# A change to a kernel

A Trainium2 kernel in Tile. Each change is traced through the code before it is run; then its result is given, and at the end why.

## The inputs

The reference program's inputs, by name, type and shape:

~~~text
x: float32 [8, 512, 256]
cond_256: float32 [8, 64]
L0_cond_attn_gamma_w: float32 [256, 64]
L0_cond_attn_beta_w: float32 [256, 64]
L0_cond_W_q: float32 [256, 256]
L0_cond_W_k: float32 [256, 256]
L0_cond_W_v: float32 [256, 256]
L0_cond_W_o: float32 [256, 256]
L0_cond_attn_alpha_w: float32 [256, 64]
L0_cond_ffn_gamma_w: float32 [256, 64]
L0_cond_ffn_beta_w: float32 [256, 64]
L0_cond_gate_w: float32 [1024, 256]
L0_cond_hidden_w: float32 [1024, 256]
L0_cond_out_w: float32 [256, 1024]
L0_cond_out_b: float32 [256]
L0_cond_ffn_alpha_w: float32 [256, 64]
L1_cond_weight: float32 [256]
L1_cond_bias: float32 [256]
L1_cond_lin_w: float32 [256, 64]
L1_cond_lin_b: float32 [256]
~~~

## The kernel

This version passes the check below.

~~~python
from contextlib import ExitStack
import numpy as np
import concourse.bacc as bacc
import concourse.bass as bass
import concourse.tile as tile
from concourse import mybir
from concourse._compat import with_exitstack
from concourse.bass_utils import run_bass_kernel_spmd
from concourse.masks import make_identity
F32 = mybir.dt.float32
F32R = mybir.dt.float32r
I32 = mybir.dt.int32
AF = mybir.ActivationFunctionType
ALU = mybir.AluOpType
AX = mybir.AxisListType
PSUM = bass.MemoryType.PSUM
P = 128
B, L, D = 8, 512, 256
H, DH = 16, 16
DP = 32
VB = 2 * DH + 2
DT = 64
DHID = 4 * D
NC = L // P
NCC = D // P
NF = DHID // P
NCH = 2 * B
L2 = L // 2
HS, KQ = 64, 59
EPS_RMS = 1e-6
EPS_LN = 1e-5
SCALE = 0.25
LEAD = 14
HTB = 4
EB = 5
ORDERED = {mybir.EngineType.PE}
@with_exitstack
def block_kernel(ctx: ExitStack, tc: tile.TileContext, a: dict, out: bass.AP):
    nc = tc.nc
    const = ctx.enter_context(tc.tile_pool(name="const", bufs=1))
    work = ctx.enter_context(tc.tile_pool(name="work", bufs=1))
    small = ctx.enter_context(tc.tile_pool(name="small", bufs=3))
    psum = ctx.enter_context(tc.tile_pool(name="psum", bufs=7, space=PSUM))
    avp = ctx.enter_context(tc.tile_pool(name="avp", bufs=1, space=PSUM))
    def bank(name):
        return psum.tile([P, L], F32, tag="bank", name=name)
    def raw_tile(shape, name):
        return work.tile(shape, F32, tag="hT", name=name, bufs=HTB)
    xn_of, x1_of = {}, {}
    rows_dma = []
    def load(dst, src):
        if rows_dma:
            with tc.issue_after(rows_dma[-1]):
                nc.sync.dma_start(out=dst, in_=src)
        else:
            nc.sync.dma_start(out=dst, in_=src)
    def load_xn(b):
        xn_of[b] = work.tile([P, NC, D], F32, tag="xn", name=f"xn{b}")
        load(xn_of[b], a["x"][b].rearrange("(p c) d -> p c d", c=NC))
    def load_x1(b):
        x1_of[b] = work.tile([P, NC, D], F32, tag="x1", name=f"x1_{b}", bufs=2)
        load(x1_of[b], a["x"][b].rearrange("(p c) d -> p c d", c=NC))
    load_xn(0)
    tT = const.tile([DT + 1, B], F32, name="tT")
    load(tT, a["tT"])
    conda = work.tile([DT + 1, 4 * D], F32, tag="e", name="conda", bufs=EB)
    load(conda, a["condw"][:, : 4 * D])
    condw = const.tile([DT + 1, 3 * D], F32, name="condw")
    wraw = {}
    def load_weight(n):
        wraw[n] = raw_tile([P, NCC, D], f"raw_{n}")
        load(wraw[n], a[n].rearrange("(c p) e -> p c e", p=P))
    for n in ("wq", "wk", "wv"):
        load_weight(n)
    gbT = const.tile([P, 4 * NCC, B], F32, name="gbT")
    NB = 4
    qk2 = [const.tile([P, 2, 2, L], F32R, name=f"qk2_{i}") for i in range(NB)]
    ident = const.tile([P, P], F32, name="ident")
    make_identity(nc, ident)
    for i, t in enumerate(qk2):
        engine = nc.vector if i < 2 else nc.gpsimd
        engine.memset(t[:, 0].bitcast(F32), 0.0)
        engine.memset(t[:, 1].bitcast(F32), 1.0)
    identr = const.tile([P, P], F32R, name="identr")
    nc.vector.tensor_copy(identr, ident)
    vaug = [const.tile([P, NC * H // 2 * VB + 1], F32, name=f"vaug{i}") for i in range(2)]
    for t in vaug:
        nc.gpsimd.memset(t, 1.0)
    def split(hi, lo, src, hi_engine, lo_engine):
        if hi_engine is nc.scalar:
            nc.scalar.copy(hi, src)
        else:
            hi_engine.tensor_copy(hi, src)
        lo_engine.tensor_tensor(lo, src, hi.bitcast(F32), ALU.subtract)
    def products(out, pairs):
        n = len(pairs)
        for i, (lh, ll, rh, rl) in enumerate(pairs):
            nc.tensor.matmul(out, lhsT=lh, rhs=rh, start=(i == 0), stop=False)
            nc.tensor.matmul(out, lhsT=lh, rhs=rl, start=False, stop=False)
            nc.tensor.matmul(out, lhsT=ll, rhs=rh, start=False, stop=(i == n - 1))
    def rsqrt(v, n, tag, engine):
        y = small.tile([P, n], I32, tag=f"y{tag}", name=f"y{tag}")
        t = small.tile([P, n], F32, tag=f"t{tag}", name=f"t{tag}")
        yf = y.bitcast(F32)
        nc.vector.tensor_scalar(y, v.bitcast(I32), -0.5, float(0x5F3759DF), ALU.mult, ALU.add)
        for _ in range(3):
            if engine is nc.vector:
                nc.vector.scalar_tensor_tensor(t, v, -0.5, yf, ALU.mult, ALU.mult)
                nc.vector.tensor_tensor(t, t, yf, ALU.mult)
                nc.vector.scalar_tensor_tensor(yf, t, 1.5, yf, ALU.add, ALU.mult)
            else:
                engine.tensor_tensor(t, v, yf, ALU.mult)
                engine.tensor_tensor(t, t, yf, ALU.mult)
                engine.tensor_scalar(t, t, -0.5, 1.5, ALU.mult, ALU.add)
                engine.tensor_tensor(yf, yf, t, ALU.mult)
        return yf
    def normed(dst, src, n, tag, engine):
        ss = small.tile([P, n], F32, tag=f"ss{tag}", name="ss")
        for c in range(n):
            sq = work.tile([P, D], F32, tag="sq", name="sq", bufs=1)
            nc.scalar.activation(sq, src[:, c, :], AF.Square, accum_out=ss[:, c : c + 1])
        v = small.tile([P, n], F32, tag=f"ms{tag}", name="ms")
        nc.vector.tensor_scalar(v, ss, 1.0 / D, EPS_RMS, ALU.mult, ALU.add)
        r = rsqrt(v, n, tag, engine)
        for c in range(n):
            nc.vector.tensor_scalar(dst[:, c, :], src[:, c, :], r[:, c : c + 1], None, ALU.mult)
    def transposed(xs, hi, lo, b, gb0, name, lo_engine):
        ps = bank(f"ps_t{name}").rearrange("p (k l) -> p k l", k=NCC)
        for cc in range(NCC):
            for c in range(2):
                nc.tensor.transpose(
                    ps[:, cc, c * P : (c + 1) * P], xs[:, c, cc * P : (cc + 1) * P], ident
                )
        for cc in range(NCC):
            gamma = gbT[:, gb0 + cc, b : b + 1]
            beta = gbT[:, gb0 + NCC + cc, b : b + 1]
            xf = work.tile([P, L2], F32, tag="xf", name="xf", bufs=2)
            nc.scalar.activation(xf, ps[:, cc], AF.Identity, bias=beta, scale=gamma)
            split(hi[:, cc], lo[:, cc], xf, nc.vector, lo_engine)
    def condition_rows(ps, b, blocks):
        t = work.tile([DT + 1, P], F32, tag="trep", name=f"trep{b}", bufs=2)
        nc.gpsimd.tensor_copy(t, tT[:, b : b + 1].broadcast_to([DT + 1, P]))
        for k, i in enumerate(blocks):
            nc.tensor.matmul(
                ps[:, k * D : (k + 1) * D],
                lhsT=t,
                rhs=condw[:, i * D : (i + 1) * D],
                start=True,
                stop=True,
            )
    w2p = {}
    def weight_parts(n, hi_engine, lo_engine):
        w2p[n] = tuple(const.tile([P, NCC, D], F32R, name=f"{n}_{i}") for i in "hl")
        split(*w2p[n], wraw.pop(n), hi_engine, lo_engine)
    def conditions():
        ps = bank("ps_gb")
        for i in range(4 * NCC):
            nc.tensor.matmul(
                ps[:, i * B : (i + 1) * B],
                lhsT=conda[:, i * P : (i + 1) * P],
                rhs=tT,
                start=True,
                stop=True,
            )
        nc.scalar.copy(gbT.rearrange("p i b -> p (i b)"), ps[:, : 4 * NCC * B])
    xT_of, stage, al_of = {}, {}, {}
    def parts_tile(name):
        return work.tile([P, 2, NCC, L], F32R, tag="T", name=name)
    def prep_norm(b):
        normed(xn_of[b], xn_of[b], NC, "a", nc.vector if b == 0 else nc.gpsimd)
    def prep_transpose(b, half):
        if half == 0:
            xT_of[b] = parts_tile(f"xT{b}")
        t = xT_of[b][:, :, :, half * L2 : (half + 1) * L2]
        xs = xn_of[b][:, 2 * half : 2 * half + 2]
        engine = nc.vector if b == 0 else nc.gpsimd
        transposed(xs, t[:, 0], t[:, 1], b, 0, f"a{b}_{half}", engine)
    qk_ps = {}
    def prep_qk(n, i, l0=0, l1=L):
        b, c = divmod(n, 2)
        x = xT_of[b]
        wh, wl = w2p[("wq", "wk")[i]]
        if l0 == 0:
            qk_ps[n, i] = bank(f"ps_qk{n}_{i}")
        ps = qk_ps[n, i][:, l0:l1]
        products(
            ps,
            [
                (
                    wh[:, cc, c * P : (c + 1) * P],
                    wl[:, cc, c * P : (c + 1) * P],
                    x[:, 0, cc, l0:l1],
                    x[:, 1, cc, l0:l1],
                )
                for cc in range(NCC)
            ],
        )
        if i == 0 and l0 == 0:
            stage[n] = work.tile([P, 4, L], F32R, tag="qks", name=f"qks{n}")
        t = stage[n][:, :, l0:l1]
        split(t[:, 1 + i], t[:, 3 * i], ps, nc.scalar, nc.vector)
    def qk_rows(g, us=(0, 1)):
        n, gp = divmod(g, 2)
        t = stage[n]
        dst = qk2[g % NB].rearrange("(r f) i u l -> r f i u l", f=4)
        for u in us:
            rows = slice((2 * gp + u) * 2 * DH, (2 * gp + u + 1) * 2 * DH)
            for f, parts in enumerate((t[:, 1:3], t[:, 1::2], t[:, 0::2])):
                d = nc.sync.dma_start(
                    out=dst[:, f, :, u, :].bitcast(F32), in_=parts[rows].bitcast(F32)
                )
        rows_dma.append(d.ins)
    def prep_v(b, half):
        x = xT_of[b]
        wh, wl = w2p["wv"]
        ps = bank(f"ps_v{b}_{half}").rearrange("p (c d) -> p c d", d=D)
        for i in range(2):
            c = slice((2 * half + i) * P, (2 * half + i + 1) * P)
            products(
                ps[:, i, :],
                [
                    (x[:, 0, cc, c], x[:, 1, cc, c], wh[:, cc, :], wl[:, cc, :])
                    for cc in range(NCC)
                ],
            )
        n = NC * H // 2
        dst = vaug[b % 2][:, : n * VB].rearrange("p (g e) -> p g e", e=VB)
        dst = dst[:, half * n // 2 : (half + 1) * n // 2]
        src = ps.rearrange("p c (h j d) -> p (c h) j d", j=2, d=DH)
        for j in range(2):
            nc.scalar.copy(dst[:, :, 3 * j : 3 * j + 2 * DH - 1 : 2], src[:, :, j])
    def prep_alpha(b):
        ps = bank(f"ps_al{b}")
        condition_rows(ps, b, (0,))
        al_of[b] = work.tile([P, D], F32, tag="ala", name=f"ala{b}")
        nc.vector.tensor_copy(al_of[b], ps[:, :D])
    def unit(i):
        g, r = divmod(i, 8)
        return (g, r // 2, r % 2) if g else (g, r % 4, r // 4)
    nmax, nparts = {}, {}
    def max_unit(i):
        g, qc, u = unit(i)
        if i % 8 == 0:
            nmax[g] = small.tile([P, NC, 2, 2], F32, tag="nm", name=f"nm{i}", bufs=2)
        t = qk2[g % NB]
        for j in range(2):
            ps = bank(f"ps_m{i}_{j}")
            rows = slice(j * HS, j * HS + KQ)
            nc.tensor.matmul(
                ps,
                lhsT=t[rows, 0, u, qc * P : (qc + 1) * P],
                rhs=t[rows, 1, u, :],
                start=True,
                stop=True,
            )
            nc.vector.tensor_reduce(
                nmax[g][:, qc, u, j : j + 1], ps, AX.X, ALU.max, negate=True
            )
        if i % 8 == 7 and g > 0:
            max_split(g)
    def max_split(g, us=slice(2)):
        if g not in nparts:
            nparts[g] = small.tile([P, NC, 2, 2, 2], F32R, tag="nhl", name=f"nhl{g}", bufs=2)
        t = nparts[g][:, :, us]
        split(t[..., 0], t[..., 1], nmax[g][:, :, us], nc.vector, nc.vector)
    def max_rows(g, us=(0, 1)):
        t = nparts[g][:, :, us[0] : us[-1] + 1]
        n = 4 * len(us)
        ps = bank(f"ps_mt{g}_{us[0]}").bitcast(F32R)[:n]
        for qc in range(NC):
            nc.tensor.transpose(
                ps[:, qc * P : (qc + 1) * P], t[:, qc].rearrange("p u j t -> p (u j t)"), identr
            )
        m = work.tile([n, L], F32R, tag="mrow", name=f"mrow{g}_{us[0]}")
        nc.scalar.copy(m, ps.bitcast(F32))
        for i in range(2 * len(us)):
            u, j = us[i // 2], i % 2
            r = j * HS + KQ
            d = nc.sync.dma_start(
                out=qk2[g % NB][r : r + 5 : 4, 0, u, :].bitcast(F32),
                in_=m[2 * i : 2 * i + 2].bitcast(F32),
            )
        rows_dma.append(d.ins)
    es = {}
    def score_unit(i):
        g, kc, u = unit(i)
        t = qk2[g % NB]
        e = work.tile([P, 2, L], F32, tag="e", name=f"e{i}", bufs=EB)
        for j in range(2):
            ps = bank(f"ps_s{i}_{j}")
            rows = slice(j * HS, (j + 1) * HS)
            nc.tensor.matmul(
                ps,
                lhsT=t[rows, 1, u, kc * P : (kc + 1) * P],
                rhs=t[rows, 0, u, :],
                start=True,
                stop=True,
            )
            nc.scalar.activation(e[:, j, :], ps, AF.Exp, scale=SCALE)
        es[g, kc, u] = e
    avs, ovs, ods = {}, {}, {}
    def values(g, kc, us=(1, 0)):
        b, i = divmod(g, 4)
        if g not in avs:
            avs[g] = avp.tile([P, L], F32, tag="av", name=f"av{g}")
        for u in us:
            e = es.pop((g, kc, u))
            for j in (1, 0):
                h = 2 * u + j
                v = (kc * H // 2 + 2 * i + u) * VB + 3 * j
                nc.tensor.matmul(
                    avs[g][h * DP : (h + 1) * DP, :],
                    lhsT=vaug[b % 2][:, v : v + DP],
                    rhs=e[:, j, :],
                    start=(kc == 0),
                    stop=(kc == NC - 1),
                )
        if kc < NC - 1 or 1 not in us:
            return
        sb = work.tile([P, L], F32, tag="avsb", name=f"avsb{g}")
        nc.scalar.copy(sb, avs.pop(g))
        c, gp = divmod(i, 2)
        if gp == 0:
            ovs[b, c] = work.tile([P, L], F32, tag="ov", name=f"ov{b}_{c}", bufs=2)
        if i == 0:
            ods[b] = work.tile([H, L], F32, tag="od", name=f"od{b}")
        nc.sync.dma_start(out=ovs[b, c][gp * HS : (gp + 1) * HS, :], in_=sb[0::2, :])
        for j in range(2):
            r = 4 * i + j
            first = (1, DP + 29)[j]
            nc.sync.dma_start(out=ods[b][r : r + 3 : 2, :], in_=sb[first :: 2 * DP, :])
    rhl, rrow, o_of = {}, {}, {}
    def denominators(b):
        od = ods.pop(b)
        ps = bank(f"ps_d{b}")[:, : NC * H]
        for c in range(NC):
            nc.tensor.transpose(
                ps[:, c * H : (c + 1) * H], od[:, c * P : (c + 1) * P], ident[:H, :H]
            )
        r = small.tile([P, NC, H], F32, tag="rec", name="rec", bufs=1)
        nc.vector.reciprocal(r, ps.rearrange("p (c h) -> p c h", h=H))
        t = small.tile([P, NC, 2, H], F32R, tag="rhl", name="rhl", bufs=1)
        split(t[:, :, 0], t[:, :, 1], r, nc.vector, nc.vector)
        rhl[b] = t
    def denominator_rows(b):
        t = rhl.pop(b)
        ps = bank(f"ps_dr{b}").bitcast(F32R)[: 2 * H]
        for c in range(NC):
            nc.tensor.transpose(
                ps[:, c * P : (c + 1) * P], t[:, c].rearrange("p t h -> p (t h)"), identr
            )
        rrow[b] = work.tile([2 * H, L], F32R, tag="rrow", name=f"rrow{b}")
        nc.scalar.copy(rrow[b], ps.bitcast(F32))
    def normalized(b, c):
        if c == 0:
            o_of[b] = parts_tile(f"o{b}")
        ov = ovs.pop((b, c))
        ps = bank(f"ps_n{b}_{c}")
        nc.tensor.matmul(ps, lhsT=selr[:, c, :], rhs=rrow[b], start=True, stop=True)
        nc.vector.tensor_tensor(ov, ov, ps, ALU.mult)
        split(o_of[b][:, 0, c], o_of[b][:, 1, c], ov, nc.scalar, nc.gpsimd)
    def attention_out(b, half):
        o = o_of[b]
        wh, wl = w2p["wo"]
        ps = bank(f"ps_ao{b}_{half}").rearrange("p (c d) -> p c d", d=D)
        for i in range(2):
            c = slice((2 * half + i) * P, (2 * half + i + 1) * P)
            products(
                ps[:, i, :],
                [(o[:, 0, k, c], o[:, 1, k, c], wh[:, k, :], wl[:, k, :]) for k in range(NCC)],
            )
        t = work.tile([P, 2, D], F32, tag="t", name=f"ao{b}_{half}", bufs=2)
        nc.vector.tensor_tensor(
            t, ps, al_of[b].unsqueeze(1).broadcast_to([P, 2, D]), ALU.mult
        )
        two = x1_of[b][:, 2 * half : 2 * half + 2, :]
        nc.gpsimd.tensor_tensor(two, t, two, ALU.add)
    rows = const.tile([P, 2, D], F32, name="rows")
    w2 = const.tile([P, D], F32, name="w2")
    wgh = [const.tile([P, NF, 2, NCC, P], F32R, name=f"wgh_{i}") for i in "hl"]
    wout = [const.tile([P, NF, D], F32R, name=f"wout_{i}") for i in "hl"]
    ob = const.tile([2 * DP, D], F32R, name="ob")
    one2 = const.tile([2 * DP, P], F32R, name="one2")
    selr = const.tile([2 * H, 2, P], F32R, name="selr")
    def load_rows():
        for i, n in enumerate(("weight", "bias")):
            load(rows[:, i, :], a[n].partition_broadcast(P))
        nc.gpsimd.tensor_tensor(w2, rows[:, 0, :], rows[:, 0, :], ALU.mult)
        raw = raw_tile([2 * DP, D], "raw_ob")
        load(raw, a["out_b"].partition_broadcast(2 * DP))
        nc.vector.tensor_copy(ob, raw)
        nc.vector.tensor_tensor(ob[DP:], raw[DP:], ob[DP:].bitcast(F32), ALU.subtract)
        nc.gpsimd.memset(one2.bitcast(F32), 0.0)
        for r in (0, DP):
            nc.gpsimd.memset(one2[r : r + 1].bitcast(F32), 1.0)
        sel = raw_tile([2 * H, 2, P], "sel")
        load(sel, a["sel"])
        nc.gpsimd.tensor_copy(selr, sel)
    def load_wo():
        load_weight("wo")
        weight_parts("wo", nc.scalar, nc.gpsimd)
    def load_wgh(f):
        raw = raw_tile([P, 2, NCC, P], f"rawg{f}")
        load(raw, a["wgh"][f])
        split(wgh[0][:, f], wgh[1][:, f], raw, nc.scalar, nc.gpsimd)
    def load_wout(f):
        raw = raw_tile([P, 2, D], f"rawo{f}")
        load(raw, a["wout"][f : f + 2].rearrange("f p d -> p f d"))
        split(wout[0][:, f : f + 2], wout[1][:, f : f + 2], raw, nc.scalar, nc.gpsimd)
    alf, shf, xs_of, fT, hTs, accs = {}, {}, {}, {}, {}, {}
    def ffn_rows(b):
        ps = bank(f"ps_fa{b}")
        condition_rows(ps, b, (1, 2))
        al = work.tile([P, D], F32, tag="alf", name=f"alf{b}")
        sh = work.tile([P, D], F32, tag="shf", name=f"shf{b}")
        nc.vector.tensor_copy(al, ps[:, :D])
        nc.scalar.activation(sh, ps[:, D:], AF.Tanh)
        nc.gpsimd.tensor_tensor(sh, sh, rows[:, 1, :], ALU.add)
        nc.gpsimd.tensor_tensor(sh, sh, rows[:, 0, :], ALU.mult)
        nc.gpsimd.tensor_tensor(sh, sh, rows[:, 1, :], ALU.add)
        alf[b], shf[b] = al, sh
    def ffn_norm(b, half):
        xs = work.tile([P, 2, D], F32, tag="xs", name=f"xs{b}_{half}")
        normed(xs, x1_of[b][:, 2 * half : 2 * half + 2], 2, "f", nc.gpsimd)
        xs_of[b, half] = xs
    def ffn_transpose(b, half):
        t = work.tile([P, 2, NCC, L2], F32R, tag="fT", name=f"fT{b}_{half}", bufs=2)
        transposed(xs_of.pop((b, half)), t[:, 0], t[:, 1], b, 2 * NCC, f"f{b}_{half}", nc.gpsimd)
        fT[b, half] = t
    def hidden(b, half, f):
        x = fT[b, half]
        ps = bank(f"ps_h{b}_{half}_{f}").rearrange("p (i l) -> p i l", i=2)
        for i in range(2):
            products(
                ps[:, i],
                [
                    (wgh[0][:, f, i, cc], wgh[1][:, f, i, cc], x[:, 0, cc], x[:, 1, cc])
                    for cc in range(NCC)
                ],
            )
        h = work.tile([P, L2], F32, tag="h", name=f"h{b}_{half}_{f}", bufs=2)
        nc.scalar.activation(h, ps[:, 0], AF.Tanh, scale=0.5)
        nc.vector.scalar_tensor_tensor(h, h, 1.0, ps[:, 0], ALU.add, ALU.mult)
        nc.vector.scalar_tensor_tensor(h, h, 0.5, ps[:, 1], ALU.mult, ALU.mult)
        t = work.tile([P, 2, L2], F32R, tag="hT", name=f"hT{b}_{half}_{f}", bufs=HTB)
        split(t[:, 0], t[:, 1], h, nc.scalar, nc.gpsimd)
        hTs[b, half, f] = t
    def ffn_out(b, half, f):
        if f == 0:
            accs[b, half] = bank(f"ps_y{b}_{half}").rearrange("p (c d) -> p c d", d=D)
            nc.tensor.matmul(
                accs[b, half],
                lhsT=one2,
                rhs=ob.unsqueeze(1).broadcast_to([2 * DP, 2, D]),
                start=True,
                stop=False,
            )
        ps, t = accs[b, half], hTs.pop((b, half, f))
        for c in range(2):
            for i, j in ((0, 0), (0, 1), (1, 0)):
                nc.tensor.matmul(
                    ps[:, c, :],
                    lhsT=t[:, i, c * P : (c + 1) * P],
                    rhs=wout[j][:, f, :],
                    start=False,
                    stop=(f == NF - 1 and c == 1 and i == 1),
                )
    def finish(b, half):
        n = 2
        x2 = x1_of[b][:, 2 * half : 2 * half + 2, :]
        t = work.tile([P, 2, D], F32, tag="t", name=f"t{b}_{half}", bufs=2)
        nc.vector.tensor_tensor(
            t, accs.pop((b, half)), alf[b].unsqueeze(1).broadcast_to([P, n, D]), ALU.mult
        )
        nc.vector.tensor_tensor(x2, t, x2, ALU.add)
        st = small.tile([P, n, 6], F32, tag="st", name="st")
        mv = small.tile([P, n, 2], F32, tag="mv", name="mv")
        for i in range(n):
            nc.vector.bn_stats(st[:, i, :], x2[:, i, :])
            nc.vector.bn_aggr(mv[:, i, :], st[:, i, :])
        v = small.tile([P, n], F32, tag="v", name="v")
        nc.vector.tensor_scalar(v, mv[:, :, 1], EPS_LN, None, ALU.add)
        r = rsqrt(v, n, "l", nc.vector)
        for i in range(n):
            nc.vector.tensor_scalar(
                x2[:, i, :], x2[:, i, :], mv[:, i, 0:1], r[:, i : i + 1], ALU.subtract, ALU.mult
            )
        engine = nc.vector if b == B - 1 else nc.gpsimd
        nc.vector.tensor_tensor(x2, x2, w2.unsqueeze(1).broadcast_to([P, n, D]), ALU.mult)
        engine.tensor_tensor(x2, x2, shf[b].unsqueeze(1).broadcast_to([P, n, D]), ALU.add)
        nc.sync.dma_start(
            out=out[b].rearrange("(p c) d -> p c d", c=NC)[:, 2 * half : 2 * half + 2, :], in_=x2
        )
    plan = {}
    def at(t, f, *args):
        plan.setdefault(t, []).append((f, args))
    UB = 32
    for b in range(B):
        t = UB * (b - 1)
        if b > 0:
            if b > 1:
                at(t - 12, load_xn, b)
            at(max(t, 4), prep_norm, b)
            for half in range(2):
                at(t + 11 + half, prep_transpose, b, half)
                at(t + 13 + half, prep_qk, 2 * b, half)
                at(t + 16 + half, prep_v, b, half)
                at(t + 26 + half, prep_qk, 2 * b + 1, half)
            at(t + 14, qk_rows, 4 * b)
            at(t + 17, qk_rows, 4 * b + 1)
            at(t + 27, qk_rows, 4 * b + 2)
            at(t + 33, qk_rows, 4 * b + 3)
        at(t + UB + 18, load_x1, b)
        at(t + UB + 20, prep_alpha, b)
        t = UB * (b + 1)
        at(t + 3, denominators, b)
        at(t + 4, denominator_rows, b)
        for half in range(2):
            at(t + 5 + half, normalized, b, half)
            at(t + 8 + half, attention_out, b, half)
        at(t + 10, ffn_rows, b)
        for half in range(2):
            t0 = t + 14 + 16 * half
            at(t0 - 4, ffn_norm, b, half)
            at(t0 - 1, ffn_transpose, b, half)
            for f in range(NF):
                at(t0 + 2 * f, hidden, b, half, f)
                at(t0 + 2 * f + 3, ffn_out, b, half, f)
            at(t0 + 2 * NF + 2, finish, b, half)
    at(6, load_rows)
    at(7, load_wo)
    for f in range(NF):
        at(8 + 2 * f, load_wgh, f)
        if f % 2 == 0:
            at(9 + 4 * f, load_wout, f)
    nu = UB * B
    weight_parts("wq", nc.vector, nc.vector)
    prep_norm(0)
    conditions()
    weight_parts("wk", nc.scalar, nc.gpsimd)
    weight_parts("wv", nc.scalar, nc.gpsimd)
    for half in range(2):
        prep_transpose(0, half)
    for half in range(2):
        for i in range(2):
            prep_qk(0, i, half * L2, (half + 1) * L2)
    qk_rows(0, (0,))
    qk_rows(0, (1,))
    qk_rows(1)
    m = 0
    for u in range(2):
        for _ in range(4):
            max_unit(m)
            m += 1
        max_split(0, slice(u, u + 1))
        if u == 0:
            max_rows(0, (0,))
            prep_v(0, 0)
            prep_v(0, 1)
    at(3, max_rows, 0, (1,))
    at(0, prep_qk, 1, 0)
    at(1, prep_qk, 1, 1)
    at(3, qk_rows, 2)
    at(3, load_xn, 1)
    at(3, load, condw, a["condw"][:, 4 * D :])
    at(5, qk_rows, 3)
    with tc.manual_schedule(engines=ORDERED):
        for i in range(max(plan) + 1):
            if i < nu:
                score_unit(i)
                for _ in range(2):
                    if m < min(nu, i + min(LEAD, 11 + i // 2) + 1):
                        max_unit(m)
                        m += 1
                if i % 8 == 4 and i + 4 < nu:
                    max_rows((i + 4) // 8)
            if 1 <= i <= 8:
                g, kc, u = unit(i - 1)
                values(g, kc, (u,))
            if i % 2 == 1 and 11 <= i <= nu + 1:
                values(*unit(i - 3)[:2])
            for f, args in plan.get(i, ()):
                f(*args)
def kernel(**inputs):
    g = {k: np.asarray(v) for k, v in inputs.items()}
    l0 = {k[len("L0_cond_") :]: v for k, v in g.items() if k.startswith("L0_cond_")}
    l1 = {k[len("L1_cond_") :]: v for k, v in g.items() if k.startswith("L1_cond_")}
    tT = np.ones((DT + 1, B), np.float32)
    tT[:DT] = g["cond_256"].T
    condw = np.zeros((DT + 1, 7 * D), np.float32)
    names = ("attn_gamma_w", "attn_beta_w", "ffn_gamma_w", "ffn_beta_w", "attn_alpha_w", "ffn_alpha_w")
    for i, w in enumerate([l0[n] for n in names] + [l1["lin_w"]]):
        condw[:DT, i * D : (i + 1) * D] = w.T
    condw[DT, 6 * D :] = l1["lin_b"]
    def hidden_blocks(w):
        return w.reshape(NF, P, NCC, P).transpose(0, 3, 2, 1)
    sel = np.zeros((2, H, 2, 8, DH), np.float32)
    for h in range(H):
        sel[:, h, h // 8, h % 8] = 1.0
    sel = sel.reshape(2 * H, 2, P)
    arrays = {
        "x": g["x"],
        "tT": tT,
        "condw": condw,
        "wq": l0["W_q"].T,
        "wk": l0["W_k"].T,
        "wv": l0["W_v"].T,
        "wo": l0["W_o"].T,
        "sel": sel,
        "wgh": np.stack([hidden_blocks(l0["gate_w"]), hidden_blocks(l0["hidden_w"])], axis=2),
        "wout": l0["out_w"].T.reshape(NF, P, D),
        "out_b": l0["out_b"],
        "weight": l1["weight"],
        "bias": l1["bias"],
    }
    arrays = {k: np.ascontiguousarray(v) for k, v in arrays.items()}
    nc = bacc.Bacc("TRN2", target_bir_lowering=False, num_devices=1)
    aps = {
        k: nc.dram_tensor(k, v.shape, mybir.dt.from_np(v.dtype), kind="ExternalInput").ap()
        for k, v in arrays.items()
    }
    out = nc.dram_tensor("out", (B, L, D), F32, kind="ExternalOutput").ap()
    with tile.TileContext(nc, schedule_with_timeline_sim=True) as tc:
        block_kernel(tc, aps, out)
    r = run_bass_kernel_spmd(nc, [arrays], core_ids=[0])
    return r.results[0]["out"]
~~~

## The check

Each version is built for the chip and then run in the instruction-level simulator with its race detector on. The run must end, and the outputs must be finite and agree with the reference within bounds. A version can fail by a data race, a semaphore race, a deadlock, NaN or inf, wrong values, a read of memory that it has not written, or a refusal by the build. The simulator fills memory that was never written with NaN and refuses most reads of bytes that still belong to an earlier tile. Tile gives a tile its slot at its first write; tiles of one tag take their slots in the order in which the code first writes them, while other ready work may be reordered; a deadlock over slots is found when the kernel is built.

## Change 1, to the kernel above

~~~diff
--- before.py
+++ after.py
@@ -33,7 +33,7 @@
 LEAD = 14
 HTB = 4
 EB = 5
-ORDERED = {mybir.EngineType.PE}
+ORDERED = {mybir.EngineType.PE, mybir.EngineType.Activation, mybir.EngineType.DVE}
 @with_exitstack
 def block_kernel(ctx: ExitStack, tc: tile.TileContext, a: dict, out: bass.AP):
     nc = tc.nc
~~~

### Trace

1. The diff has one hunk. `ORDERED` grows from `{PE}` to `{PE, Activation, DVE}` and is used only in `tc.manual_schedule(engines=ORDERED)` around the main loop. No shape, index, bank, tag or `bufs` value changes. What changes is that ScalarE and VectorE instructions traced in the loop must now issue in written order, as TensorE's already do. The body of `manual_schedule` is not printed; this meaning is taken from the name and its argument.

2. Data dependencies and the `issue_after(rows_dma[-1])` edges all point to earlier-written instructions. Such edges agree with written order and cannot form a cycle alone. The only edge that can point forward is a slot wait: when all slots of its tag are held, a tile's first write waits for the last access of one of the tiles that hold them. Question for each tag: is that last access written before the new first write?

3. Tag `e`, `EB = 5`. At odd i, `score_unit(i)` comes before `values(*unit(i - 3)[:2])`. At i=11 the live tiles are units 8, 9, 10 and 11, four of five. For i=1..8 each unit is consumed one trip later. At the last trips, i=255 holds 252..255 and i=257 consumes 254 and 255. Closed.

4. Tag `hT`, 4 slots. The raw tiles are consumed within their own functions, the last at i=33. `hidden` runs at t0+2f and `ffn_out` at t0+2f+3, so two or so tiles are live, starting at t0=46 for b=0. This fits.

5. Tag `bank`, 7 slots. `ps_y` lives from t0+3 to `finish` at t0+18, and the next half's begins at t0+19, so one is held long. Other banks are drained inside the function that fills them. `av`, one slot: g=0 spans i=1..8 and g=1 starts at 11. No forward wait in either.

6. Tag `T`, one slot. In offsets from a multiple of 32, `o` lives 5..9 and `xT` lives 11..27; xT0 is last read at i=1 and xT1 is written at 11. Tag `qks`, one slot: `stage[2]` is written at 13 after `qk_rows(3)` at 5; `stage[3]` at 26 follows `qk_rows(5)` at 17. `xn`: xn2 is loaded at 20, after the transposes of xn1 at 11 and 12. All backward.

7. Tag `x1`, two slots: `load_x1(2)` is at 82, and x1_0's last use, `finish(0, 1)`, must be dated. `NF = 1024/128 = 8`; for b=0, t=32, and half 1 has t0 = 32+14+16 = 62, so `finish` is at 62+16+2 = 80. 80 precedes 82, so this slot is fine. `ala`: written at 20, read at 40 and 41, rewritten at 52.

8. Tag `alf`: `al = work.tile([P, D], F32, tag="alf", name=f"alf{b}")` has no `bufs`, and the pool is `bufs=1`: one slot. `ffn_rows(b)` is at t+10: alf0 at i=42, alf1 at i=74. Readers are the `alf[b].unsqueeze(1)...` multiplies in `finish`: half 0 at 46+18=64, half 1 at 80. So alf1's first write at 74 needs a slot whose last reader is written six trips later.

9. Does the old ordering tolerate that? `nc.vector.tensor_copy(al, ps[:, :D])` is VectorE, then unordered, so it could be put off until after the reader at 80. Its bank stays occupied, leaving others for PE, and PE reads neither alf nor shf. Nothing on the ordered PE queue needs the new tile.

10. Under the change, both ends are on VectorE: `tensor_copy(al, ...)` for alf1 at i=74 and `nc.vector.tensor_tensor(t, accs.pop((b, half)), alf[b]...)` of `finish(0, 1)` at i=80. Written order puts the copy first; the slot puts the copy after the multiply. The multiply cannot pass the copy on an ordered engine. That is a closed cycle, independent of timing.

11. Tag `shf` has the same shape: `nc.scalar.activation(sh, ...)` at 74 on the now ordered ScalarE waits for the addition of shf0 in `finish(0, 1)` at 80. That addition needs later VectorE work and hidden-layer results needing later ScalarE `Tanh` calls, so ScalarE closes a second cycle.

12. Remaining tags: `xs` is written at t+10 and read by the transpose at t+13, then at 26 and 29; `rrow` is used at offsets 4 to 6; `fT` has two slots. None adds a forward wait.

13. The forecast rests on `alf`: one slot, rewritten at i=74 while its reader stands at i=80 on the same ordered engine. The scheduler can release neither, so the build should report a slot deadlock before any simulation. No race or value fault can come earlier. The residual doubt is whether `manual_schedule` enforces strict order, as its printed name and use suggest.

Verdict before the run: it deadlocks (chance of passing: 4 in 100).

### Result

The version deadlocked.

~~~text
DeadlockException: Deadlock detected!
Tile trep3_4606 (needed by I-4607, InstTensorCopy from kernel.py::142) is waiting for a slot of tag 'trep' of pool 'work' (bufs=2); all of that tag's slots are held by trep2_3254, trep2_4122.
Tile alf1_2774 (needed by I-2776, InstTensorCopy from kernel.py::416) is waiting for a slot of tag 'alf' of pool 'work' (bufs=1); all of that tag's slots are held by alf0_1488.
Tile ps_s76_0_2845 (needed by I-2846, InstMatmult from kernel.py::292) is waiting for a slot of tag 'bank' of pool 'psum' (bufs=7); all of that tag's slots are held by ps_fa1_2769, ps_m89_0_2813, ps_m89_1_2816, ps_s75_0_2807, ps_s75_1_2810, ps_ta3_0_2831, ps_y0_1_2414.
If the tiles on a line above must be live at the same time, raise bufs= for their tag or give some of them another tag.
  line 623, in kernel: with tile.TileContext(nc, schedule_with_timeline_sim=True) as tc:
~~~

## Trying a fix

Steps 8, 10 and 11 found this: the message has `alf1_2774` wanting the one `alf` slot held by `alf0_1488`. The blocked queues retain `ps_fa1_2769` and the other banks. The repair puts each `ffn_rows` after the preceding block's last `finish`; moving it cures `shf` too, without extra memory.

~~~diff
--- before.py
+++ after.py
@@ -519,5 +519,5 @@
             at(t + 5 + half, normalized, b, half)
             at(t + 8 + half, attention_out, b, half)
-        at(t + 10, ffn_rows, b)
+        at(t + 18, ffn_rows, b)
         for half in range(2):
             t0 = t + 14 + 16 * half
~~~

For b=1, `ffn_rows` moves from 74 to 82, after `finish(0, 1)` at 80 and before `finish(1, 0)` at 96; every block repeats this spacing. Both `alf` and `shf` waits then point backward. A recount of `e`, `hT`, `T`, `x1`, `ov`, `od` and the banks finds no other forward wait, and no space is added. The remaining risk is a fault hidden behind the deadlock, such as a semaphore race under the new order. Chance of passing: 88 in 100.

The patched version passed the check.

The patched version passed the check; it was not run on a chip. The patch cures the fault: it keeps all three engines in `ORDERED` and moves only the date of `ffn_rows`. The rows now start eight trips later. The run does not show separately that `shf` would have deadlocked. Giving `alf` and `shf` `bufs=2` would need 2 KiB more per partition, which the pools as they stand do not leave; it was not run.

## Why change 1 failed

A slot wait must not point forward on an engine kept in written order: a tile's first write cannot wait for a reader written later on that engine. The rule follows from the slot handling stated under the check and from `ORDERED`. In the first kernel the same single slot stood, but only PE was ordered, so the VectorE copy could be delayed past the multiply.

On a chip. The build stops while the instructions are being ordered, so no program exists and nothing reaches a chip.

The trace in hindsight. The forecast was right. Step 10 decided it, on the dates of step 8. One side statement is too broad, without effect on the forecast. Step 4 says that the raw tiles are consumed within their own functions, but those of wq, wk and wv are loaded by `load_weight` and consumed later by `weight_parts`. Step 12's "Remaining tags" lists only three and omits `trep`, which the message shows waiting, likely because Pool ran ahead. Step 1 guessed the meaning of `manual_schedule`, whose body is not printed; the deadlock supports that reading. Step 11's second cycle, over shf1, is sound by the code: `hidden(0, 1, 7)` at 76 needs a Tanh written after the one at 74. The message does not list shf1, so it stays unconfirmed; the patched version removes that forward wait too, because `ffn_rows` writes both tiles.

To carry over. When an engine is added to a strictly ordered set, check for each tag that fewer than `bufs` earlier tiles have an access written after the new tile's first write. If `bufs` of them do, it is fatal where those accesses, or work that they need, stand behind that write or behind a reader of the new tile on an ordered engine.
